# A change to a kernel

A Trainium2 kernel in raw Bass. Each change is traced through the code before it is run; then its result is given, and at the end why.

## The inputs

From the reference program:

~~~python
kernel_name = 'mk_gnn_ffn_d1_gnn_r8_e10ea5'
~~~

The reference program's inputs, by name, type and shape:

~~~text
x: float32 [3750, 256]
src: int32 [120000]
dst: int32 [120000]
edge_type_8: int32 [120000]
L0_gnn_conv_weights: float32 [8, 4, 256, 64]
L0_gnn_attn_l: float32 [8, 4, 64]
L0_gnn_attn_r: float32 [8, 4, 64]
L0_gnn_h_bias: float32 [256]
L0_ffn_Wr: float32 [256, 8]
L0_ffn_br: float32 [8]
L0_ffn_ln_g: float32 [8, 256]
L0_ffn_ln_b: float32 [8, 256]
L0_ffn_W1: float32 [8, 256, 1024]
L0_ffn_b1: float32 [8, 1024]
L0_ffn_W2: float32 [8, 1024, 256]
L0_ffn_b2: float32 [8, 256]
~~~

## The kernel

This version passes the check below. Parts that the changes do not touch are left out, as marked.

~~~python
from contextlib import ExitStack
import numpy as np
import concourse.bass as bass
import concourse.mybir as mybir
F32 = mybir.dt.float32
I32 = mybir.dt.int32
U32 = mybir.dt.uint32
ALU = mybir.AluOpType
ACT = mybir.ActivationFunctionType
AX = mybir.AxisListType
P = 128
N_NODES = 3750
N_EDGES = 120000
D = 256
HEADS = 4
HD = D // HEADS
RELS = 8
EXPERTS = 8
HID = 1024
TILES = -(-N_NODES // P)
ROWS = TILES * P
KD = D // P
KH = HID // P
FW = D + HEADS
UNIT = 128
BLK = 2
EBLOCKS = -(-N_EDGES // (BLK * UNIT))
CHUNK_ROWS = (EBLOCKS + 1) * BLK
PAIRS = EBLOCKS + TILES - 1
GB = 16
GU = GB * BLK
assert GU * HEADS == P
SIZES = [GB] * ((PAIRS - 18) // GB) + [10, 8]
GROUPS = len(SIZES)
BASES = [sum(SIZES[:g]) for g in range(GROUPS)]
assert sum(SIZES) == PAIRS and all(n % 2 == 0 and 0 < n <= GB for n in SIZES)
QUAD = 4
# ... lines 38 to 50 left out
C_ID, C_IOTA, C_MASKU, C_SELH, C_IOTA8, C_MASKB, C_THR, C_NUMBER, C_TILE, C_SELHT, C_TRI, C_HEAD, C_SLOT = (
# ... lines 52 to 71 left out
def pair_numbers():
    n = np.full((GROUPS, GB), PAIRS, np.float32)
    for g in range(GROUPS):
        n[g, :SIZES[g]] = BASES[g] + np.arange(SIZES[g])
    return np.broadcast_to(n.reshape(1, GROUPS * GB), (TILES - 1, GROUPS * GB))
class Chain:
    def __init__(self, eng, sem):
        self.eng, self.sem, self.base, self.n = eng, sem, 0, 0
# ... lines 80 to 88 left out
def mean_var(dve, step, stats, mean, var):
# ... lines 90 to 92 left out
    step(dve.scalar_tensor_tensor(mean, mean, 0.25, mean, ALU.mult, ALU.mult))
    step(dve.scalar_tensor_tensor(var, var, 1.0 / D, mean, ALU.mult, ALU.add))
    step(dve.tensor_tensor(mean, even, odd, ALU.add))
    step(dve.tensor_scalar(mean, mean, 0.5, None, ALU.mult))
def node_stage(nc, sb, x, conv, conv_t, attn, edges, numbers_dram, feats, slots_x, cst_dram):
    with ExitStack() as ctx:
        def t(name, shape, dt=F32):
            return ctx.enter_context(nc.sbuf_tensor(name, shape, dt))
        def sem(name):
            return ctx.enter_context(nc.semaphore(name))
        W = D + 2 * HEADS
        BUFS = 3
        BATCHES = ((0, 6), (6, 18), (18, TILES))
        wext = t("wext", [P, KD, RELS, W])
# ... lines 107 to 118 left out
        last_i = t("last_i", [LBP, LBJ, 1], I32)
# ... lines 120 to 124 left out
        numbers = t("numbers", [steps, GROUPS * GB])
        passed = t("passed", [steps, GROUPS * GB])
        at_pair = t("at_pair", [P, GROUPS, GB])
        row = t("row", [1, GROUPS * GB])
        psF = ctx.enter_context(nc.psum_tensor("psF", [P, BUFS, 2, 512], F32))
        psT = ctx.enter_context(nc.psum_tensor("psT", [P, 512], F32))
        psW = ctx.enter_context(nc.psum_tensor("psW", [P, 512], F32))
        assert GROUPS * GB <= 512
# ... lines 133 to 143 left out
        xs, er_sb, cst, acc = sb["xs"], sb["er"], sb["cst"], sb["acc"]
        ident = cst[:, C_ID:C_ID + P]
        feats_tiles = feats.rearrange("(n r) w -> n (r w)", r=RELS)
        x_tiles = x.rearrange("(t p) f -> p t f", p=P)
        last_of = edges[0:EBLOCKS * BLK].rearrange("(p j k) h c e -> p j k h c e", j=LBJ, k=BLK)[:, :, BLK - 1, 0, 0, UNIT - 1:UNIT]
# ... lines 149 to 151 left out
        def act_done(n):
            return sum(on_act(m) for m in range(n + 1))
        def dve_done(n):
            return n + 1 - act_done(n)
        def evacuate(eng, copy, mine, done, i):
# ... lines 157 to 159 left out
            for n in range(4 * i, 4 * i + 4):
# ... lines 161 to 164 left out
                copy(frow[:, q, 2 * pair:2 * pair + 2], psF[:, n % BUFS, :, 0:FW])
                copy(er_sb[:, i].rearrange("p (h r) -> p r h", r=RELS)[:, 2 * pair:2 * pair + 2],
                     psF[:, n % BUFS, :, FW:W]).then_inc(done, 1)
        with nc.Block() as block:
            @block.sync
            def _(sp):
                sp.dma_start(attn_c[:], attn.rearrange("(k p) a -> p k a", p=P)).then_inc(attn_in, 16)
                sp.dma_start(cst[:], cst_dram).then_inc(cst_in, 16)
# ... lines 173 to 178 left out
                for b, (lo, hi) in enumerate(BATCHES[1:], 1):
# ... lines 180 to 183 left out
                for i in range(TILES):
# ... lines 185 to 189 left out
                    if i == 2:
                        sp.wait_ge(acc_zero, 1)
                        sp.dma_start(slots_x.rearrange("(k p) f -> p k f", p=P),
                                     acc[:, 0:1, 0:D].to_broadcast([P, SLOTS // P, D])).then_inc(slots_zero, 16)
# ... lines 194 to 200 left out
            def _(dve):
# ... lines 202 to 214 left out
                def normalise(i):
                    if i >= 2:
                        dve.wait_ge(xT_ready, i - 1)
                    dve.tensor_scalar(xh[:, i % 2], xs[:, i], mean[:, i:i + 1], rstd[:, i:i + 1],
                                      ALU.subtract, ALU.mult).then_inc(xh_ready, 1)
                def count_blocks():
                    dve.wait_ge(last_in, 32)
                    step(dve.tensor_copy(last_f[:], last_i[:].rearrange("p j o -> p (j o)")))
                    step(dve.tensor_tensor(below[:], last_f[:].unsqueeze(2).to_broadcast([LBP, LBJ, steps]),
                                           cst[0:LBP, C_THR:C_THR + steps].unsqueeze(1).to_broadcast([LBP, LBJ, steps]),
                                           ALU.is_lt))
                    dve.tensor_reduce(belows[:], below[:].rearrange("p j d -> p d j"), AX.X, ALU.add).then_inc(counts_ready, 1)
                def pass_pairs():
                    dve.wait_ge(counted, 1)
                    step(dve.tensor_tensor(stair[:], psW[0:steps, 0:1], cst[0:steps, C_NUMBER:C_NUMBER + 1], ALU.add))
                    dve.tensor_scalar(passed[:], numbers[:], stair[:], None, ALU.is_gt).then_inc(passed_ready, 1)
                def place_pairs():
                    dve.wait_ge(placed, 1)
# ... lines 233 to 238 stand in the diff
                    step(dve.tensor_reduce(sb["tile_of"][:], at_pair[:], AX.X, ALU.add))
                    step(dve.tensor_scalar(sb["tile_off"][:], sb["tile_of"][:], -float(P), None, ALU.mult))
                dve.memset(ones[:], 1.0)
                step(dve.memset(eps[:], EPS))
                dve.wait_ge(cst_in, 16)
                dve.wait_ge(attn_in, 16)
                for k in range(KD):
                    ins = dve.tensor_tensor(attn_d[:, k], attn_c[:, k].unsqueeze(2).to_broadcast([P, RELS * 2, HEADS]),
                                            cst[:, C_HEAD + k * HEADS:C_HEAD + (k + 1) * HEADS].unsqueeze(1).to_broadcast(
                                                [P, RELS * 2, HEADS]), ALU.mult)
# ... lines 249 to 254 left out
                for k in range(KD):
                    ins = dve.tensor_copy(wext[:, k, :, D:W], psW[:, k * 64:(k + 1) * 64].rearrange("p (r c) -> p r c", r=RELS))
# ... lines 257 to 273 left out
            def _(act):
                def deviation(b):
                    lo, hi = BATCHES[b]
                    act.wait_ge(var_ready, b + 1)
                    act.activation(std[:, lo:hi], std[:, lo:hi], ACT.Sqrt, bias=eps[:]).then_inc(std_ready, 1)
                deviation(0)
                deviation(1)
                for i in range(TILES):
                    act.wait_ge(xT_ready, i + 1)
                    act.copy(xT[:, i % 2].rearrange("p k c -> p (k c)"), psT[:, 0:D]).then_inc(xT_copied, 1)
                    if i == 1:
                        deviation(2)
                    evacuate(act, act.copy, on_act, copied_act, i)
            @block.tensor
            def _(pe):
                def turn(i):
                    pe.wait_ge(xh_ready, i + 1)
                    if i >= 1:
                        pe.wait_ge(xT_copied, i)
                    for k in range(KD):
                        ins = pe.transpose(psT[:, k * P:(k + 1) * P], xh[:, i % 2, k * P:(k + 1) * P], ident)
                    ins.then_inc(xT_ready, 1)
                pe.wait_ge(attn_ready, 1)
                pe.wait_ge(wt_in, 16 * KD)
                for k in range(KD):
                    for r in range(RELS):
                        at = k * 64 + r * 2 * HEADS
                        for c in range(KD):
                            ins = pe.matmul(psW[:, at:at + 2 * HEADS], wt[:, c, r, k * P:(k + 1) * P],
# ... lines 303 to 305 left out
                turn(0)
                pe.wait_ge(w_in, 16 * KD)
                pe.wait_ge(w_ready, 1)
                for i in range(TILES):
                    pe.wait_ge(xT_copied, i + 1)
                    for pair in range(4):
# ... lines 312 to 317 left out
                        for j in range(2):
                            for k in range(KD):
                                ins = pe.matmul(psF[:, n % BUFS, j, 0:W], xT[:, i % 2, k], wext[:, k, 2 * pair + j],
                                                start=k == 0, stop=k == KD - 1)
                        ins.then_inc(pair_ready, 1)
                        if pair == 1 and i + 1 < TILES:
                            turn(i + 1)
                    if i == PLAN0 - 2:
                        pe.wait_ge(counts_ready, 1)
                        pe.matmul(psW[0:steps, 0:2], belows[:], ones[:, 0:2], start=True, stop=True).then_inc(counted, 1)
# ... lines 328 to 334 stand in the diff
        def psum(name, shape):
            return ctx.enter_context(nc.psum_tensor(name, shape, F32))
# ... lines 337 to 342 stand in the diff
        selh = cst[:, C_SELH:C_SELH + HEADS]
        selht = cst[0:HEADS, C_SELHT:C_SELHT + P]
        iota8 = cst[:, C_IOTA8:C_IOTA8 + RELS]
        meta = t("meta", [P, 2, 3 * UNIT], I32)
        rows = t("rows", [P, 3, UNIT])
        reset = t("reset", [P, 2, UNIT + 1])
# ... lines 349 to 359 stand in the diff
        seg = t("seg", [P, 2, UNIT])
        dn = t("dn", [P, UNIT])
        spread = t("spread", [P, 5, GU])
        lv = t("lv", [HEADS, 8, GU + 1])
        yz = t("yz", [HEADS, 2, GU])
        first_hot = t("first_hot", [HEADS, P])
        phi_log = t("phi_log", [HEADS, 1])
        phi_diag = t("phi_diag", [HEADS, HEADS])
# ... lines 368 to 375 stand in the diff
        psP = psum("psP", [P, BANKS, 512])
        S_ET, S_LV, S_YZ, S_PHI, S_DT = 0, 128, 288, 352, 356
        SLOTS_Q = GU // QUAD
        LAG = 3
        PQ = QUAD // BLK
# ... lines 381 to 387 stand in the diff
        squared = sem("squared")
        v_step = sem("v_step_edges")
        carrier = sem("carrier")
        edge_rows = edges.rearrange("t h c e -> (t h) (c e)")
        def quads(g):
# ... lines 393 to 398 stand in the diff
            return BASES[g] // PQ if isinstance(g, int) else g * SLOTS_Q
        def landed(g, q):
            if isinstance(g, int):
                return 16 * BLK * sum(SIZES[q:g + 1:2])
            return 8 * BLK * GB * g + 16 * BLK * GB - 8 * BLK * GB * q
        def each_period(eng, body, first, last_loop):
            for g in range(first):
# ... lines 406 to 410 left out
            for g in range(first + 2 * loops, GROUPS):
                body(g, g % 2)
        def there(g):
            return not isinstance(g, int) or 0 <= g < GROUPS
        LAST_LOOP = GROUPS - 4
        with nc.Block() as block:
            @block.sync
            def _(sp):
                def load_meta(g, q):
                    for b in range(GB):
# ... lines 421 to 432 stand in the diff
                def gather_features(g, q, reuse=True):
                    wait_apart(pool, idx_ready, g + 1, carrier)
                    for j in range(quads(g)):
                        if reuse:
                            wait_apart(pool, sum_ready, pairs_before(g - 2) + PQ * j + PQ, carrier)
                        for u in range(j * QUAD, (j + 1) * QUAD):
                            pool.indirect_dma_start(gath[:, q, u], None, feats,
                                                    bass.IndirectOffsetOnAxis(ap=idxT[:, q, u:u + 1], axis=0)).then_inc(gath_in[q], 16)
                each_period(pool, lambda g, q: gather_features(g, q, not isinstance(g, int) or g >= 2), 2, GROUPS - 3)
            @block.vector
            def _(dve):
                step = Chain(dve, v_step)
                def meta_rows(g, q):
                    dve.wait_ge(meta_in[q], 8 * GB * g + 16 * GB - 8 * GB * q)
                    dst, src, typ = (meta[:, q, k * UNIT:(k + 1) * UNIT] for k in range(3))
                    dve.scalar_tensor_tensor(rows[:, 0], src, float(RELS), typ, ALU.mult, ALU.add)
                    dve.tensor_copy(rows[:, 2], typ)
                    dve.tensor_scalar(rows[:, 1], dst, sb["tile_off"][:, bass.ds(g, 1)], None, ALU.add).then_inc(rows_ready, 1)
                    dve.wait_ge(rows_ready, g + 1)
                    dve.tensor_scalar(cat[:, q, 2:4], rows[:, 1, 0:UNIT:UNIT - 1], 64.0, sb["tile_of"][:, bass.ds(g, 1)],
                                      ALU.mult, ALU.add)
                    dve.tensor_copy(cat[:, q, 4:5], rows[:, 1, 0:1])
                    dve.memset(reset[:, q, 0:UNIT + 1:UNIT], 0.0)
                    step(dve.tensor_tensor(reset[:, q, 1:UNIT], rows[:, 1, 1:UNIT], rows[:, 1, 0:UNIT - 1], ALU.not_equal))
                    dve.tensor_scalar(reset[:, q, 1:UNIT], reset[:, q, 1:UNIT], -BIG, None, ALU.mult)
                def meta_columns(g, q):
                    dve.wait_ge(rowsT_ready, g + 1)
                    step(dve.tensor_tensor(typeT[:, q], psS[:, 2 * P:3 * P:HEADS].unsqueeze(2).to_broadcast([P, GU, RELS]),
                                           iota8.unsqueeze(1).to_broadcast([P, GU, RELS]), ALU.is_equal))
                    dve.tensor_copy(idxT[:, q], psS[:, 0:P:HEADS])
                    dve.tensor_scalar(ndlT[:, q], psS[:, P:2 * P:HEADS], -1.0, None, ALU.mult).then_inc(idx_ready, 1)
                def pick_right(g, q):
                    dve.wait_ge(er_done, quads_before(g) + quads(g))
                    all4 = er_all[:].rearrange("p (u h r) -> p u h r", u=GU, r=RELS)
                    step(dve.tensor_tensor(all4, psE[:].rearrange("p b (u h r) -> p (b u) h r", r=RELS, h=HEADS),
                                           typeT[:, q].unsqueeze(2).to_broadcast([P, GU, HEADS, RELS]), ALU.mult))
                    step(dve.tensor_reduce(er_e[:], all4, AX.X, ALU.add))
                def logits(g, q):
# ... lines 471 to 473 left out
                    dve.scalar_tensor_tensor(e_sb[:, 1], e_sb[:, 0], SLOPE, e_sb[:, 0], ALU.mult, ALU.max).then_inc(e_ready, 1)
                def chunk_maxima(g, q):
                    fwd, bwd = reset[:, q, 0:UNIT], reset[:, q, UNIT:0:-1]
                    dve.wait_ge(eT_ready, g + 1)
                    step(dve.tensor_tensor_scan(seg[:, 0], fwd, psS[:, S_ET:S_ET + UNIT], -BIG, ALU.add, ALU.max))
                    step(dve.tensor_tensor_scan(seg[:, 1, ::-1], bwd, seg[:, 0, ::-1], -BIG, ALU.add, ALU.max))
                    step(dve.tensor_copy(cat[:, q, 0:2], seg[:, 1, 0:UNIT:UNIT - 1]))
                    dve.tensor_tensor(spread[:], cat[:, q].unsqueeze(2).to_broadcast([P, 5, GU]),
                                      masku.unsqueeze(1).to_broadcast([P, 5, GU]), ALU.mult).then_inc(spread_ready, 1)
                def chain_maxima(g, q):
# ... lines 484 to 486 left out
                    used = SIZES[g] * BLK if isinstance(g, int) else GU
                    dve.wait_ge(lv_ready, g + 1)
                    step(dve.tensor_copy(k_last[:, 1:GU + 1], kl))
                    dve.tensor_scalar(first_hot[:], iota[0:HEADS, :], fp[:, 0:1], None, ALU.is_equal)
                    step(dve.tensor_tensor(go_on[:, 0:GU], kf, k_last[:, 0:GU], ALU.is_equal))
                    dve.tensor_tensor(single[:, 0:GU], kf, k_last[:, 1:GU + 1], ALU.is_equal)
                    step(dve.tensor_scalar(no_go[:, 0:GU], go_on[:, 0:GU], 1.0, BIG, ALU.subtract, ALU.mult))
                    step(dve.tensor_scalar(single[:, 0:GU], single[:, 0:GU], 1.0, BIG, ALU.subtract, ALU.mult))
# ... lines 495 to 505 left out
                    step(dve.tensor_tensor(phi_log[:], phi_log[:], go_on[:, 0:1], ALU.mult))
                    dve.tensor_scalar(phi_diag[:], ident[0:HEADS, 0:HEADS], phi_log[:], None, ALU.mult).then_inc(yz_ready, 1)
                    dve.tensor_copy(k_last[:, 0:1], k_last[:, used:used + 1])
                    step(dve.tensor_copy(r_last[:, 0:1], r_last[:, used:used + 1]))
                def shifts(g, q):
                    fwd, bwd = reset[:, q, 0:UNIT], reset[:, q, UNIT:0:-1]
                    dve.wait_ge(yzT_ready, g + 1)
                    step(dve.tensor_tensor(yz_all[:], psS[:, S_YZ:S_YZ + 2 * GU].rearrange("p (y u) -> p y u", y=2),
                                           masku.unsqueeze(1).to_broadcast([P, 2, GU]), ALU.mult))
# ... lines 515 to 517 left out
                    dve.tensor_tensor(dn[:], psS[:, S_ET:S_ET + UNIT], seg[:, 1], ALU.subtract).then_inc(dn_ready, 1)
                def load_tiles(g, j):
                    if j >= quads(g):
                        return None
                    at = []
                    for b in range(PQ * j, PQ * j + PQ):
                        d = dve.value_load(pair_tile[0:1, bass.ds(g, 1), b], min_val=0, max_val=TILES - 1)
                        at.append(acc[:, bass.ds(d, 1), :].rearrange("p a w -> p (a w)"))
                    return at
                def scale(g, q, j):
                    if j >= quads(g):
                        return
                    feat = gath[:, q, j * QUAD:(j + 1) * QUAD, 0:D].rearrange("p u (h d) -> p u h d", h=HEADS)
                    alpha = psA[:, j * QUAD * HEADS:(j + 1) * QUAD * HEADS].rearrange("p (u h) -> p u h", h=HEADS)
                    dve.tensor_tensor(feat, feat, alpha.unsqueeze(3).to_broadcast([P, QUAD, HEADS, HD]),
                                      ALU.mult).then_inc(scaled, 1)
                def add(g, j, into):
                    if j >= quads(g):
                        return
                    for b in range(PQ * j, PQ * j + PQ):
                        dve.wait_ge(sum_ready, pairs_before(g) + b + 1)
                        dve.tensor_tensor(into[b % PQ], into[b % PQ], psP[:, b % BANKS, 0:FW], ALU.add).then_inc(sum_used, 1)
                        dve.wait_ge(sum_used, pairs_before(g) + b + 1)
                def carry_over(g, into):
                    dve.tensor_tensor(into[:, D:FW], into[:, D:FW], phi[:], ALU.mult)
                    feat = into[:, 0:D].rearrange("p (h d) -> p h d", h=HEADS)
                    step(dve.tensor_tensor(feat, feat, phi[:].unsqueeze(2).to_broadcast([P, HEADS, HD]), ALU.mult))
# ... lines 545 to 554 left out
                def period(g, q):
                    if not isinstance(g, int) or g == LAST_LOOP + 1:
# ... lines 557 to 563 left out
                    scale(before, 1 - q, 4)
                    chunk_maxima(g, q)
                    add(before, 3, sums3)
                    scale(before, 1 - q, 5)
# ... lines 568 to 570 left out
                    scale(before, 1 - q, 6)
                    scale(before, 1 - q, 7)
# ... lines 573 to 577 left out
                    scale(g, q, 0)
# ... lines 579 to 583 left out
                    scale(g, q, 1)
# ... lines 585 to 588 left out
                    scale(g, q, 2)
                    add(g, 1, sums1)
                    scale(g, q, 3)
                    if there(g + 1):
                        pick_right(g + 1, 1 - q)
                    assert isinstance(g, int) or step.n == STEPS, step.n
                each_period(dve, period, 1, LAST_LOOP)
                last, q = GROUPS - 1, (GROUPS - 1) % 2
                for j in range(2, SLOTS_Q):
                    scale(last, q, j + 2)
                    add(last, j, load_tiles(last, j))
            @block.scalar
            def _(act):
                def one_hot(g, q, j):
                    if j >= quads(g):
                        return
                    if j == 0:
                        act.wait_ge(idx_ready, g + 1)
                    if not isinstance(g, int) or g >= 2:
# ... lines 608 to 630 stand in the diff
                    act.activation(phi[:], psS[:, S_PHI:S_PHI + HEADS], ACT.Exp)
                    act.activation(psA[:, 0:P], psS[:, S_DT:S_DT + P], ACT.Exp)
# ... lines 633 to 639 stand in the diff
                def meta_rows(g):
                    pe.wait_ge(rows_ready, g + 1)
# ... lines 642 to 656 stand in the diff
                    W = RELS * HEADS
                    tables = []
# ... lines 659 to 673 stand in the diff
                            pe.wait_ge(sum_used, pairs_before(g) + b - BANKS + 1)
                        elif not isinstance(g, int) or g > 0:
                            pe.wait_ge(sum_used, pairs_before(g))
                        for u in range(b * BLK, (b + 1) * BLK):
                            ins = pe.matmul(psP[:, b % BANKS, 0:FW], hot[:, q, u], gath[:, q, u],
                                            start=u % BLK == 0, stop=u % BLK == BLK - 1)
                        ins.then_inc(sum_ready, 1)
# ... lines 681 to 696 stand in the diff
                            total(g - 1, 1 - q, s + LAG)
                        else:
                            total(g, q, s - (SLOTS_Q - LAG))
                    slot(0)
                    slot(1)
                    pe.wait_ge(spread_ready, g + 1)
                    pe.matmul(psS[0:HEADS, S_LV:S_LV + 5 * GU], selh, spread[:].rearrange("p k u -> p (k u)"),
                              start=True, stop=True).then_inc(lv_ready, 1)
                    slot(2)
                    pe.wait_ge(yz_ready, g + 1)
                    pe.matmul(psS[:, S_PHI:S_PHI + HEADS], first_hot[:], phi_diag[:], start=True, stop=True)
                    pe.matmul(psS[:, S_YZ:S_YZ + 2 * GU], selht, yz[:].rearrange("p y u -> p (y u)"),
                              start=True, stop=True).then_inc(yzT_ready, 1)
                    slot(3)
                    pe.wait_ge(dn_ready, g + 1)
# ... lines 712 to 718 stand in the diff
def route_stage(nc, sb, bias, wr, br, slots_x):
    with ExitStack() as ctx:
        def t(name, shape, dt=F32):
            return ctx.enter_context(nc.sbuf_tensor(name, shape, dt))
        def sem(name):
            return ctx.enter_context(nc.semaphore(name))
        TE = TILES * EXPERTS
        cst, acc, xs, slot_i, weight = sb["cst"], sb["acc"], sb["xs"], sb["slot_i"], sb["weight"]
        ident = cst[:, C_ID:C_ID + P]
# ... lines 728 to 747 left out
        keep = t("keep", [P, EXPERTS, TILES])
        upto = t("upto", [P, EXPERTS, TILES])
        place = t("place", [P, EXPERTS, TILES])
        need_i = t("need_i", [P, EXPERTS], I32)
# ... lines 752 to 758 left out
        slot_col = t("slot_col", [P, 2, 2], I32)
# ... lines 760 to 771 left out
        def tile(ap, i):
            return ap[:, bass.ds(i, 1), :].rearrange("p a f -> p (a f)")
        with nc.Block() as block:
            @block.sync
            def _(sp):
                sp.dma_start(bias_all[:], bias.to_broadcast([P, D])).then_inc(small_in, 16)
                sp.dma_start(wr_sb[:], wr.rearrange("(k p) e -> p k e", p=P)).then_inc(small_in, 16)
                sp.dma_start(br_all[:], br.to_broadcast([P, EXPERTS])).then_inc(small_in, 16)
            @block.scalar
            def _(act):
                act.wait_ge(var_ready, 1)
                act.activation(std[:], std[:], ACT.Sqrt, bias=eps[:]).then_inc(std_ready, 1)
                with act.Fori(0, TILES // 2) as i:
                    for q in range(2):
                        act.wait_ge(xtT_ready, i * 2 + q + 1)
                        act.copy(xtT[:, q].rearrange("p k c -> p (k c)"), psT[:, q, 0:D]).then_inc(xtT_copied, 1)
                act.wait_ge(var_ready, 2)
                act.activation(std[:], std[:], ACT.Sqrt, bias=eps[:]).then_inc(std_ready, 1)
# ... lines 790 to 792 left out
            def _(pe):
                pe.wait_ge(small_in, 48)
                for i in range(TILES):
# ... lines 796 to 798 left out
                    for k in range(KD):
                        ins = pe.transpose(psT[:, i % 2, k * P:(k + 1) * P], xt[:, i, k * P:(k + 1) * P], ident)
# ... lines 801 to 809 left out
                pe.matmul(psC[:, 0, 0:TE], cst[:, C_TRI:C_TRI + P], counts, start=True, stop=True)
                pe.matmul(psC[:, 1, 0:TE], ones[:], counts, start=True, stop=True).then_inc(counted, 1)
            @block.vector
            def _(dve):
# ... lines 814 to 825 left out
                step(dve.memset(keep[:], 1.0))
                step(dve.memset(keep[:, :, 0:1], 0.0))
# ... lines 828 to 830 left out
                for h in range(HEADS):
                    part = acc[:, :, h * HD:(h + 1) * HD]
                    ins = dve.tensor_tensor(part, part, rden[:, :, h:h + 1].to_broadcast([P, TILES, HD]), ALU.mult)
                step(ins)
                step(dve.tensor_tensor(acc[:, :, 0:D], acc[:, :, 0:D], bias_all[:].unsqueeze(1).to_broadcast([P, TILES, D]), ALU.add))
                step(dve.tensor_tensor(xs[:], xs[:], acc[:, :, 0:D], ALU.add))
                norms(xs, 1)
                with dve.Fori(0, TILES) as i:
                    dve.tensor_scalar(tile(xt, i), tile(xs, i), mean[:, bass.ds(i, 1)], rstd[:, bass.ds(i, 1)],
                                      ALU.subtract, ALU.mult).then_inc(xt_ready, 1)
# ... lines 841 to 844 left out
                step(dve.tensor_tensor(prob[:], psL[:, 0:TE].rearrange("p (t e) -> p t e", e=EXPERTS),
                                       br_all[:].unsqueeze(1).to_broadcast(per), ALU.add))
                step(dve.tensor_reduce(col[:], prob[:], AX.X, ALU.max))
                step(dve.tensor_tensor(prob[:], prob[:], col[:].unsqueeze(2).to_broadcast(per), ALU.subtract))
# ... lines 849 to 852 left out
                step(dve.tensor_tensor(prob[:], prob[:], col[:].unsqueeze(2).to_broadcast(per), ALU.mult))
                iota = cst[:, C_IOTA8:C_IOTA8 + EXPERTS].unsqueeze(1).to_broadcast(per)
                for k, (of, hot) in enumerate(((prob, hot1), (left, hot2))):
                    step(dve.tensor_reduce(top[:, k], of[:], AX.X, ALU.max))
                    step(dve.tensor_tensor(work[:], of[:], top[:, k].unsqueeze(2).to_broadcast(per), ALU.not_equal))
                    step(dve.scalar_tensor_tensor(work[:], work[:], float(EXPERTS), iota, ALU.mult, ALU.add))
                    step(dve.tensor_reduce(col[:], work[:], AX.X, ALU.min))
                    step(dve.tensor_tensor(hot[:], iota, col[:].unsqueeze(2).to_broadcast(per), ALU.is_equal))
                    if k == 0:
                        step(dve.scalar_tensor_tensor(left[:], hot1[:], -2.0, prob[:], ALU.mult, ALU.add))
                step(dve.tensor_tensor(col[:], top[:, 0], top[:, 1], ALU.add))
                step(dve.reciprocal(col[:], col[:]))
                dve.tensor_tensor(weight[:], top[:], col[:].unsqueeze(1).to_broadcast([P, 2, TILES]), ALU.mult)
# ... lines 866 to 869 left out
                step(dve.tensor_tensor_scan(upto[:].rearrange(flat), keep[:].rearrange(flat), psC[:, 1, 0:TE], 0.0, ALU.mult, ALU.add))
                step(dve.tensor_scalar(need[:], upto[:, :, TILES - 1], float(SLOT_TILE - 1), None, ALU.add))
# ... lines 872 to 874 left out
                step(dve.tensor_scalar(need[:], need[:], float(SLOT_TILE), None, ALU.mult))
                step(dve.tensor_tensor_scan(ends[:], ones[:, 0:EXPERTS], need[:], 0.0, ALU.mult, ALU.add))
                step(dve.tensor_tensor(base[:], ends[:], need[:], ALU.subtract))
                step(dve.tensor_tensor(place[:].rearrange(flat), upto[:].rearrange(flat), psC[:, 1, 0:TE], ALU.subtract))
                step(dve.tensor_tensor(place[:].rearrange(flat), place[:].rearrange(flat), psC[:, 0, 0:TE], ALU.add))
                step(dve.tensor_tensor(place[:], place[:], base[:].unsqueeze(2).to_broadcast([P, EXPERTS, TILES]), ALU.add))
                for k, hot in enumerate((hot1, hot2)):
                    step(dve.tensor_tensor(work[:], hot[:], place[:].rearrange("p e t -> p t e"), ALU.mult))
                    step(dve.tensor_reduce(slot_f[:, k], work[:], AX.X, ALU.add))
                step(dve.tensor_copy(slot_i[:], slot_f[:]))
                step(dve.tensor_tensor(done[:], ends[0:1].unsqueeze(1).to_broadcast([1, SLOT_TILES, EXPERTS]),
# ... lines 886 to 889 left out
                def to_send(at, q):
                    dve.tensor_copy(slot_col[:, q], slot_i[:, :, bass.ds(at, 1)].rearrange("p k a -> p (k a)"))
                    dve.tensor_scalar(xn[:, q], tile(xt, at), mean[:, bass.ds(at, 1)], rstd[:, bass.ds(at, 1)],
                                      ALU.subtract, ALU.mult).then_inc(xn_ready, 1)
# ... lines 894 to 909 left out
def expert_stage(nc, sb, experts1, experts2, b2, slots_x, slots_y):
    with ExitStack() as ctx:
        def t(name, shape, dt=F32):
            return ctx.enter_context(nc.sbuf_tensor(name, shape, dt))
        def sem(name):
            return ctx.enter_context(nc.semaphore(name))
# ... lines 916 to 918 left out
        BANKS = 4
        N = SLOT_TILES
        ident = sb["cst"][:, C_ID:C_ID + P]
# ... lines 922 to 953 left out
        with nc.Block() as block:
            @block.sync
            def _(sp):
# ... lines 957 to 961 left out
                def load_first(e, q):
                    sp.dma_start(w1buf[:, q], experts1[bass.ds(e * P, P), :]).then_inc(w1_in[q], 16)
                def load_second(e, q):
                    sp.dma_start(w2buf[:, q], experts2[bass.ds(e * P, P), :]).then_inc(w2_in[q], 16)
                    sp.dma_start(b2_all[:, q], b2[bass.ds(e, 1), :].to_broadcast([P, D])).then_inc(w2_in[q], 16)
# ... lines 967 to 976 left out
                def body(s, q, has_next, has_after):
                    if not isinstance(s, int) or s + 3 < N:
# ... lines 979 to 987 left out
                    sp.dma_start(slots_y[bass.ds(s * SLOT_TILE, SLOT_TILE), :].rearrange("(j p) f -> p j f", p=P),
# ... lines 989 to 993 left out
            def _(pe):
                def turn(s, q, first=False):
                    pe.wait_ge(x_in[q], (s - q) * 8 + 16)
                    if not first:
                        pe.wait_ge(xe_ready, s - 1)
                    for k in range(KD):
                        for j in range(HALVES):
                            ins = pe.transpose(psX[:, q, k * SLOT_TILE + j * P:k * SLOT_TILE + (j + 1) * P],
                                               xrow[:, q, j, k * P:(k + 1) * P], ident)
                    ins.then_inc(xT_ready, 1)
# ... lines 1004 to 1023 left out
                turn(0, 0, first=True)
                turn(1, 1, first=True)
                first_layer(0, 0)
                def body(s, q, has_next, has_after):
                    if has_next:
                        first_layer(s + 1, 1 - q)
                    if has_after:
                        turn(s + 2, q)
# ... lines 1032 to 1034 left out
            def _(act):
                act.sem_inc(h_used, H_CREDIT)
                def body(s, q, has_next, has_after):
                    act.wait_ge(y_copied, s * HALVES - HALVES + Y_CREDIT)
                    for m in range(KH):
                        if m % MG == 0:
                            act.wait_ge(h_ready, s * GROUPS_H + m // MG + 1)
                        act.activation(hT[:, q, m], psH[:, bank(q, m // MG), (m % MG) * SLOT_TILE:(m % MG + 1) * SLOT_TILE],
                                       ACT.Gelu, bias=w1buf[:, q, E1_B1 + m:E1_B1 + m + 1]).then_inc(h_used, 1)
                each_tile(act, body)
            @block.vector
            def _(dve):
# ... lines 1047 to 1049 left out
                def affine(s, q, first=False):
# ... lines 1051 to 1054 left out
                    for k in range(KD):
                        ins = dve.tensor_scalar(xeT[:, q, k], psX[:, q, k * SLOT_TILE:(k + 1) * SLOT_TILE],
                                                w1buf[:, q, E1_G + k:E1_G + k + 1], w1buf[:, q, E1_B + k:E1_B + k + 1],
                                                ALU.mult, ALU.add)
# ... lines 1059 to 1070 left out
def combine_stage(nc, sb, slots_y, out):
    with ExitStack() as ctx:
        xs, weight = sb["xs"], sb["weight"]
        slot_col = ctx.enter_context(nc.sbuf_tensor("slot_col_c", [P, 4, 2], I32))
# ... lines 1075 to 1082 left out
        with nc.Block() as block:
            @block.gpsimd
            def _(pool):
                with pool.Fori(0, WHOLE) as i:
                    for q in range(2):
                        at = i * 2 + q
                        pool.wait_ge(summed, at + 1)
                        pool.tensor_copy(slot_col[:, q], sb["slot_i"][:, :, bass.ds(at, 1)].rearrange(
                            "p k a -> p (k a)")).then_inc(copied, 1)
                        wait_apart(pool, copied, at + 1, carrier)
                        for k in range(2):
                            pool.indirect_dma_start(ys[:, q, k], None, slots_y, bass.IndirectOffsetOnAxis(
                                ap=slot_col[:, q, k:k + 1], axis=0)).then_inc(landed[q], 16)
            @block.vector
            def _(dve):
                dve.sem_inc(summed, 2)
                with dve.Fori(0, WHOLE) as i:
                    for q in range(2):
                        at = i * 2 + q
                        row = xs[:, bass.ds(at, 1), :].rearrange("p a f -> p (a f)")
                        dve.wait_ge(landed[q], i * 32 + 32)
                        dve.scalar_tensor_tensor(row, ys[:, q, 0], weight[:, 0, bass.ds(at, 1)], row,
                                                 ALU.mult, ALU.add).then_inc(half, 1)
                        dve.wait_ge(half, at + 1)
                        dve.scalar_tensor_tensor(row, ys[:, q, 1], weight[:, 1, bass.ds(at, 1)], row,
                                                 ALU.mult, ALU.add).then_inc(summed, 1)
            @block.sync
            def _(sp):
                with sp.Fori(0, TILES) as i:
                    sp.wait_ge(summed, i + 3)
                    sp.dma_start(out[bass.ds(i * P, P), :], xs[:, bass.ds(i, 1), :].rearrange("p a f -> p (a f)")).then_inc(stored, 16)
                sp.wait_ge(stored, 16 * TILES)
def build(nc, ins, out):
    feats = nc.dram_tensor("feats", (ROWS * RELS, FW), F32, kind="Internal").ap()
    slots_x = nc.dram_tensor("slots_x", (SLOTS, D), F32, kind="Internal").ap()
    slots_y = nc.dram_tensor("slots_y", (SLOTS, D), F32, kind="Internal").ap()
    with ExitStack() as ctx:
        def keep(name, shape, dt=F32):
            return ctx.enter_context(nc.sbuf_tensor(name, shape, dt))
        sb = {
            "cst": keep("cst", [P, C_W]),
            "xs": keep("xs", [P, TILES, D]),
            "er": keep("er", [P, TILES, RELS * HEADS]),
            "acc": keep("acc", [P, TILES, FW]),
            "tile_of": keep("tile_of", [P, GROUPS]),
# ... lines 1128 to 1140 stand in the diff
def kernel(x, src, dst, edge_type_8, L0_gnn_conv_weights, L0_gnn_attn_l, L0_gnn_attn_r, L0_gnn_h_bias, L0_ffn_Wr,
           L0_ffn_br, L0_ffn_ln_g, L0_ffn_ln_b, L0_ffn_W1, L0_ffn_b1, L0_ffn_W2, L0_ffn_b2):
    import concourse.bacc as bacc
    from concourse.bass_utils import run_bass_kernel_spmd
    def padded(a, rows, fill=0):
        a = np.asarray(a)
        return np.concatenate([a, np.full((rows - a.shape[0],) + a.shape[1:], fill, a.dtype)])
    def chunks(a, fill):
        return padded(a, CHUNK_ROWS * UNIT, fill).reshape(CHUNK_ROWS, UNIT)
    def columns(a, chunk):
        return np.asarray(a).reshape(EXPERTS, chunk, P).transpose(0, 2, 1)
    w1 = np.asarray(L0_ffn_W1).reshape(EXPERTS, KD, P, HID).transpose(0, 2, 1, 3).reshape(EXPERTS, P, KD * HID)
    w2 = np.asarray(L0_ffn_W2).reshape(EXPERTS, KH, P, D).transpose(0, 2, 1, 3).reshape(EXPERTS, P, KH * D)
    experts1 = np.concatenate([w1, columns(L0_ffn_ln_g, KD), columns(L0_ffn_ln_b, KD), columns(L0_ffn_b1, KH)], 2)
# ... lines 1155 to 1160 stand in the diff
            RELS * 2, D).T,
        "bias": np.asarray(L0_gnn_h_bias).reshape(1, D),
        "wr": np.asarray(L0_ffn_Wr),
        "br": np.asarray(L0_ffn_br).reshape(1, EXPERTS),
        "experts1": experts1.reshape(EXPERTS * P, E1_W),
        "experts2": w2.reshape(EXPERTS * P, KH * D),
        "b2": np.asarray(L0_ffn_b2),
        "consts": constants(),
# ... lines 1169 to 1172 left out
    ins = {name: nc.dram_tensor(f"in_{name}", a.shape, mybir.dt.from_np(a.dtype), kind="ExternalInput").ap()
           for name, a in arrays.items()}
    out = nc.dram_tensor("out", (ROWS, D), F32, kind="ExternalOutput").ap()
# ... lines 1176 to 1178 left out
~~~

## The check

Each version is built for the chip and then run in the instruction-level simulator with its race detector on. The run must end, and the outputs must be finite and agree with the reference within bounds. A version can fail by a data race, a semaphore race, a deadlock, NaN or inf, wrong values, a read of memory that it has not written, or a refusal by the build. The simulator fills memory that was never written with NaN and refuses most reads of bytes that still belong to an earlier tile. The race detector takes semaphore waits and drains, with what follows from them, as order. Queue order serves between TensorE's matmuls and transposes, except in the row-tile case below; on another engine it does not order a compute instruction's write after an earlier compute instruction's read, whatever the distance. It also counts as data races, when nothing orders them, two engines on one PSUM bank and 32-partition quadrant, reads included; two matmuls from different row tiles of one tiling mode into one bank and quadrant; and two Pool instructions in which different Q7 cores both read or both write the same 16 partitions, the cores being counted from each operand's start partition. A wait on an engine's compute instruction covers its earlier compute instructions. Most reads of SBUF or PSUM bytes last written under another tensor's name are refused, padding included.

## Change 1, to the kernel above

~~~diff
--- before.py
+++ after.py
@@ -233,6 +233,9 @@
                     flat = sb["pair_tile"][:].rearrange("p g b -> p (g b)")
                     dve.tensor_copy(flat, psW[0:1, 0:GROUPS * GB])
                     step(dve.tensor_tensor(row[:], numbers[0:1], psW[0:1, 0:GROUPS * GB], ALU.subtract))
+                    dve.tensor_copy(sb["pair_block"][:].rearrange("p g b -> p (g b)"), row[:])
+                    dve.tensor_scalar(sb["pair_node"][:], psW[:, 0:GROUPS * GB], float(P), cst[:, C_NUMBER:C_NUMBER + 1],
+                                      ALU.mult, ALU.add)
                     dve.tensor_scalar(sb["pair_row"][:].rearrange("p g b -> p (g b)"), row[:], float(BLK * HEADS), None, ALU.mult)
                     step(dve.tensor_tensor(at_pair[:], psW[:, 0:GROUPS * GB].rearrange("p (g b) -> p g b", b=GB),
                                            cst[:, C_MASKB:C_MASKB + GB].unsqueeze(1).to_broadcast([P, GROUPS, GB]), ALU.mult))
@@ -328,7 +331,7 @@
                     if i == PLAN0:
                         pe.wait_ge(passed_ready, 1)
                         pe.matmul(psW[:, 0:GROUPS * GB], ones[0:steps, :], passed[:], start=True, stop=True).then_inc(placed, 1)
-def edge_stage(nc, sb, edges, feats):
+def edge_stage(nc, sb, edges, dsts, feats):
     with ExitStack() as ctx:
         def t(name, shape, dt=F32):
             return ctx.enter_context(nc.sbuf_tensor(name, shape, dt))
@@ -337,6 +340,7 @@
         def sem(name):
             return ctx.enter_context(nc.semaphore(name))
         cst, acc, er_sb, pair_tile, pair_row = sb["cst"], sb["acc"], sb["er"], sb["pair_tile"], sb["pair_row"]
+        pair_block, pair_node = sb["pair_block"], sb["pair_node"]
         ident = cst[:, C_ID:C_ID + P]
         iota = cst[:, C_IOTA:C_IOTA + P]
         masku = cst[:, C_MASKU:C_MASKU + GU]
@@ -349,11 +353,12 @@
         cat = t("cat", [P, 2, 5])
         idxT = t("idxT", [P, 2, GU], I32)
         ndlT = t("ndlT", [P, 2, GU])
-        square = t("square", [P, 2, QUAD, P])
         typeT = t("typeT", [P, 2, GU, RELS])
         gath = t("gath", [P, 2, GU, FW])
         hot = t("hot", [P, 2, GU, P])
         hotT = t("hotT", [P, 2, QUAD * P])
+        RING = 4
+        dst_all = t("dst_all", [P, RING, QUAD * P], I32)
         er_all = t("er_all", [P, GU * RELS * HEADS])
         er_e = t("er_e", [P, GU, HEADS])
         e_sb = t("e_sb", [P, 2, P])
@@ -368,8 +373,7 @@
         yz_all = t("yz_all", [P, 2, GU])
         yz_col = t("yz_col", [P, 2])
         phi = t("phi", [P, HEADS])
-        BANKS = 3
-        psOT = psum("psOT", [P, 512])
+        BANKS = 4
         psE = psum("psE", [P, 2, 512])
         psS = psum("psS", [P, 512])
         psA = psum("psA", [P, 512])
@@ -381,7 +385,8 @@
         meta_in = [sem("meta_in0"), sem("meta_in1")]
         gath_in = [sem("gath_in0"), sem("gath_in1")]
         rows_ready, rowsT_ready, idx_ready = sem("rows_ready"), sem("rowsT_ready"), sem("idx_ready")
-        hot_ready, hotT_ready, hotT_copied, er_done = sem("hot_ready"), sem("hotT_ready"), sem("hotT_copied"), sem("er_done")
+        dst_in = [sem(f"dst_in{k}") for k in range(4)]
+        hot_ready, squaredT, hotT_ready, er_done = sem("hot_ready"), sem("squaredT"), sem("hotT_ready"), sem("er_done")
         e_ready, eT_ready, spread_ready, lv_ready = sem("e_ready"), sem("eT_ready"), sem("spread_ready"), sem("lv_ready")
         yz_ready, yzT_ready, dn_ready, dnT_ready = sem("yz_ready"), sem("yzT_ready"), sem("dn_ready"), sem("dnT_ready")
         exp_ready, scaled, sum_ready, sum_used = sem("exp_ready"), sem("scaled"), sem("sum_ready"), sem("sum_used")
@@ -393,6 +398,8 @@
             if not isinstance(g, int):
                 return SLOTS_Q
             return SIZES[g] // PQ if 0 <= g < GROUPS else 0
+        def place(g, j, n):
+            return (quads_before(g) + j if isinstance(g, int) else j) % n
         def pairs_before(g):
             return BASES[g] if isinstance(g, int) else g * GB
         def quads_before(g):
@@ -421,12 +428,28 @@
                         r = sp.value_load(pair_row[0:1, bass.ds(g, 1), b], min_val=0, max_val=(CHUNK_ROWS - BLK) * HEADS)
                         sp.dma_start(meta[b * BLK * HEADS:(b + 1) * BLK * HEADS, q],
                                      edge_rows[bass.ds(r, BLK * HEADS), :]).then_inc(meta_in[q], 16)
+                def load_dst(g, j):
+                    if j >= quads(g):
+                        return
+                    blocks = [sp.value_load(pair_block[0:1, bass.ds(g, 1), b], min_val=0, max_val=EBLOCKS)
+                              for b in range(PQ * j, PQ * j + PQ)]
+                    if j >= RING or not isinstance(g, int) or g > 0:
+                        sp.wait_ge(squaredT, PQ * (quads_before(g) + j - RING + 1))
+                    for b, r in enumerate(blocks):
+                        sp.dma_start(dst_all[:, place(g, j, RING), b * BLK * P:(b + 1) * BLK * P],
+                                     dsts[bass.ds(r, 1), :].to_broadcast([P, BLK * UNIT])).then_inc(dst_in[place(g, j, RING)], 16)
                 load_meta(0, 0)
                 load_meta(1, 1)
+                for j in range(SLOTS_Q):
+                    load_dst(0, j)
                 def period(g, q):
+                    for j in range(SLOTS_Q // 2):
+                        load_dst(g + 1, j)
                     if there(g + 2):
                         sp.wait_ge(rows_ready, g + 1)
                         load_meta(g + 2, q)
+                    for j in range(SLOTS_Q // 2, SLOTS_Q):
+                        load_dst(g + 1, j)
                 each_period(sp, period, 1, LAST_LOOP)
             @block.gpsimd
             def _(pool):
@@ -608,23 +631,32 @@
                         act.wait_ge(sum_ready, pairs_before(g - 2) + PQ * j + PQ)
                     for k in range(QUAD):
                         u = j * QUAD + k
-                        ins = act.activation(square[:, j % 2, k], iota, ACT.Square, bias=ndlT[:, q, u:u + 1])
+                        ins = act.activation(hot[:, q, u], iota, ACT.Square, bias=ndlT[:, q, u:u + 1])
                     ins.then_inc(squared, 1)
                     act.wait_ge(squared, quads_before(g) + j + 1)
-                    act.activation(hot[:, q, j * QUAD:(j + 1) * QUAD], square[:, j % 2], ACT.Relu, bias=1.0,
+                    act.activation(hot[:, q, j * QUAD:(j + 1) * QUAD], hot[:, q, j * QUAD:(j + 1) * QUAD], ACT.Relu, bias=1.0,
                                    scale=-1.0).then_inc(hot_ready, 1)
-                def copy(g, j):
+                def turned(g, j):
                     if j >= quads(g):
                         return
-                    act.wait_ge(hotT_ready, quads_before(g) + j + 1)
-                    act.copy(hotT[:, j % 2], psOT[:]).then_inc(hotT_copied, 1)
+                    act.wait_ge(dst_in[place(g, j, RING)], 16 * PQ * (dst_rounds(g, j) + 1))
+                    if j >= 2 or not isinstance(g, int) or g > 0:
+                        act.wait_ge(er_done, quads_before(g) + j - 1)
+                    for k in range(PQ):
+                        at = slice(k * BLK * P, (k + 1) * BLK * P)
+                        act.activation(hotT[:, place(g, j, 2), at], dst_all[:, place(g, j, RING), at], ACT.Square, scale=-1.0,
+                                       bias=pair_node[:, bass.ds(g * GB + PQ * j + k, 1)]).then_inc(squaredT, 1)
+                    act.wait_ge(squaredT, PQ * (quads_before(g) + j + 1))
+                    act.activation(hotT[:, place(g, j, 2)], hotT[:, place(g, j, 2)], ACT.Relu, bias=1.0, scale=-1.0).then_inc(hotT_ready, 1)
+                def dst_rounds(g, j):
+                    if not isinstance(g, int):
+                        return g * (SLOTS_Q // RING) + j // RING
+                    return (quads_before(g) + j) // RING
                 def both(g, q, js):
                     for j in js:
+                        turned(g, j)
                         one_hot(g, q, j)
-                        if j:
-                            copy(g, j - 1)
                 both(0, 0, range(SLOTS_Q))
-                copy(0, SLOTS_Q - 1)
                 def period(g, q):
                     both(g + 1, 1 - q, range(5))
                     act.wait_ge(dnT_ready, g + 1)
@@ -633,7 +665,6 @@
                     act.activation(gath[:, q, :, D:FW], psS[:, S_DT:S_DT + P].rearrange("p (u h) -> p u h", h=HEADS),
                                    ACT.Exp).then_inc(exp_ready, 1)
                     both(g + 1, 1 - q, range(5, SLOTS_Q))
-                    copy(g + 1, SLOTS_Q - 1)
                 each_period(act, period, 1, LAST_LOOP)
             @block.tensor
             def _(pe):
@@ -642,15 +673,6 @@
                     for k in range(3):
                         ins = pe.transpose(psS[:, k * P:(k + 1) * P], rows[:, k], ident)
                     ins.then_inc(rowsT_ready, 1)
-                def turn(g, q, j):
-                    if j >= quads(g):
-                        return
-                    pe.wait_ge(hot_ready, quads_before(g) + j + 1)
-                    if j or not isinstance(g, int) or g > 0:
-                        pe.wait_ge(hotT_copied, quads_before(g) + j)
-                    for k in range(QUAD):
-                        ins = pe.transpose(psOT[:, k * P:(k + 1) * P], hot[:, q, j * QUAD + k], ident)
-                    ins.then_inc(hotT_ready, 1)
                 def right_logits(g, j):
                     if not 0 <= j < quads(g):
                         return
@@ -659,15 +681,16 @@
                     for b in range(PQ * j, PQ * j + PQ):
                         d = pe.value_load(pair_tile[0:1, bass.ds(g, 1), b], min_val=0, max_val=TILES - 1)
                         tables.append(er_sb[:, bass.ds(d, 1), :].rearrange("p a c -> p (a c)"))
-                    pe.wait_ge(hotT_copied, quads_before(g) + j + 1)
+                    pe.wait_ge(hotT_ready, quads_before(g) + j + 1)
                     for k in range(QUAD):
                         u = j * QUAD + k
-                        ins = pe.matmul(psE[:, u * W // 512, u * W % 512:u * W % 512 + W], hotT[:, j % 2, k * P:(k + 1) * P],
+                        ins = pe.matmul(psE[:, u * W // 512, u * W % 512:u * W % 512 + W], hotT[:, place(g, j, 2), k * P:(k + 1) * P],
                                         tables[k // BLK], start=True, stop=True)
                     ins.then_inc(er_done, 1)
                 def total(g, q, j):
                     if j >= quads(g):
                         return
+                    pe.wait_ge(hot_ready, quads_before(g) + j + 1)
                     pe.wait_ge(scaled, quads_before(g) + j + 1)
                     for b in range(PQ * j, PQ * j + PQ):
                         if b >= BANKS:
@@ -681,16 +704,13 @@
                 meta_rows(0)
                 meta_rows(1)
                 for j in range(SLOTS_Q):
-                    turn(0, 0, j)
-                    right_logits(0, j - 1)
-                right_logits(0, SLOTS_Q - 1)
+                    right_logits(0, j)
                 def period(g, q):
                     def slot(s):
-                        turn(g + 1, 1 - q, s)
                         if s == 0:
                             pe.wait_ge(e_ready, g + 1)
                             pe.transpose(psS[:, S_ET:S_ET + P], e_sb[:, 1], ident).then_inc(eT_ready, 1)
-                        right_logits(g + 1, s - 1)
+                        right_logits(g + 1, s)
                         if s == 5 and there(g + 2):
                             meta_rows(g + 2)
                         if s < SLOTS_Q - LAG:
@@ -712,7 +732,6 @@
                     pe.transpose(psS[:, S_DT:S_DT + P], dn[:], ident).then_inc(dnT_ready, 1)
                     for s in range(4, SLOTS_Q):
                         slot(s)
-                    right_logits(g + 1, SLOTS_Q - 1)
                 each_period(pe, period, 1, LAST_LOOP)
                 for j in range(LAG, SLOTS_Q):
                     total(GROUPS - 1, (GROUPS - 1) % 2, j)
@@ -1128,13 +1147,15 @@
             "tile_off": keep("tile_off", [P, GROUPS]),
             "pair_tile": keep("pair_tile", [1, GROUPS, GB], I32),
             "pair_row": keep("pair_row", [1, GROUPS, GB], I32),
+            "pair_block": keep("pair_block", [1, GROUPS, GB], I32),
+            "pair_node": keep("pair_node", [P, GROUPS * GB]),
             "slot_i": keep("slot_i", [P, 2, TILES], I32),
             "weight": keep("weight", [P, 2, TILES]),
             "expert_of": keep("expert_of", [1, SLOT_TILES], I32),
         }
         node_stage(nc, sb, ins["x"], ins["conv"], ins["conv_t"], ins["attn"], ins["edges"], ins["numbers"], feats, slots_x,
                    ins["consts"])
-        edge_stage(nc, sb, ins["edges"], feats)
+        edge_stage(nc, sb, ins["edges"], ins["dsts"], feats)
         route_stage(nc, sb, ins["bias"], ins["wr"], ins["br"], slots_x)
         expert_stage(nc, sb, ins["experts1"], ins["experts2"], ins["b2"], slots_x, slots_y)
         combine_stage(nc, sb, slots_y, out)
@@ -1155,6 +1176,7 @@
     arrays = {
         "x": padded(x, ROWS),
         "edges": np.repeat(np.stack([chunks(dst, ROWS), chunks(src, 0), chunks(edge_type_8, 0)], 1)[:, None], HEADS, 1),
+        "dsts": chunks(dst, ROWS).reshape(-1, BLK * UNIT),
         "conv": np.asarray(L0_gnn_conv_weights).transpose(2, 0, 1, 3).reshape(D, RELS * D),
         "conv_t": np.asarray(L0_gnn_conv_weights).transpose(1, 3, 0, 2).reshape(D, RELS * D),
         "attn": np.stack([np.asarray(L0_gnn_attn_l).reshape(RELS, D), np.asarray(L0_gnn_attn_r).reshape(RELS, D)], 1).reshape(
~~~

### Trace

1. Hunks in order.
 - `place_pairs`: two DVE writes, `pair_block` (from `row`) and `pair_node` [128,512] (from `psW`, `cst` C_NUMBER).
 - `edge_stage` gains `dsts`; `square` goes; `dst_all` [128,4,512] I32 comes.
 - `psOT` goes, `BANKS` 3 to 4.
 - Semaphores: `hotT_copied` out; `squaredT` and `dst_in[0..3]` in.
 - `place(g,j,n)` helper.
 - SP: `load_dst`, after `load_meta` in the prologue and around it in each period.
 - ACT: squares go into `hot` in place; `turned` builds `hotT` from `dst_all`; `copy` goes.
 - PE: `turn` goes; `right_logits(g+1, s)` moves one slot earlier; `total` waits `hot_ready`.
 - Host: `dsts`; in `build`: `pair_block`, `pair_node`.

2. Constants. EBLOCKS = 469, TILES = 30, PAIRS = 498, SIZES = thirty 16s, then 10 and 8; GROUPS = 32. Quads per group are 8, except 5 for group 30 and 4 for group 31. LAST_LOOP = 28.

3. Space. Edge stage tensors: gath 66560, hot 32768, dst_all 8192, hotT 4096, er_all 4096, meta 3072, typeT 2048 and the small ones, together 129788 bytes. Persistent ones: xs 30720, acc 31200, er 3840, four pair tables 8192, the rest near 900, about 74850. That gives 204.6 kB plus `cst`, whose width is left out; the named columns suggest about 2.7 kB. Around 207.4 kB against about 212,800 bytes, so it fits. The node stage grows by 4096 and cannot be summed. PSUM: 4 + 2 + 1 + 1 = 8 banks, as before.

4. `place_pairs`. `row` is complete through the preceding `step`. `pair_node` has one PSUM tensor input and an SBUF pointer scalar, both legal on VectorE. `psW[:, 0:512]` is written on all 128 partitions by the matmul with `ones[0:steps, :]`. The later `step` covers both new writes, and the stage ends before SP or ACT reads them. Does C_NUMBER hold the partition index on all 128 rows? Pair n has tile = count of stairs below n, and stair d needs offset d-1 on partition d-1, so rows 0..28 hold the index. The constants' lines are left out; a fault there is not shown.

5. Values. `pair_node` = 128*tile + p. `turned` forms (node - dst)^2, at most 3840^2 = 14745600, below 2^24 and exact; Relu(1 - x) gives 1 only for equality. Padding dst is 3840, above any node 3839, so 0. Block r of `dsts` is chunks 2r and 2r+1, the same edges as the eight rows of `edge_rows` from 8r. The quad's four units map to `tables[k // BLK]`. Padding pairs have block 498 - 29 = 469, inside the 470 rows and `max_val=EBLOCKS`.

6. `dst_all` ring. Quad n uses slot n % 4 with two DMAs, 32 counts. In the loop 8g is a multiple of 4, so `j % 4` agrees. Wait: n=0 32; n=5 64 on slot 1; group 31 j=0, n=245, slot 1, 32*(61+1)=1984. SP waits `squaredT >= 2*(n-3)`, so quad n-4 has been read before its slot is refilled. Only one round is in flight per semaphore, and the wait needs both DMAs in full, as the Trainium skill's DMA page demands. No semaphore race here.

7. `hotT`. Slot n % 2; Square waits `er_done >= n-1`, that is quad n-2 consumed. For g=1, j=0: 7. The Relu waits `squaredT >= 2(n+1)`. PE reads after `hotT_ready >= n+1`. Closed at both ends.

8. `hot` in place. The wait on `sum_ready` for group g-2 precedes the first Square; `act.wait_ge(squared, ...)` precedes Relu. The removed `turn` held PE's wait on `hot_ready` ahead of `total`; `pe.wait_ge(hot_ready, quads_before(g) + j + 1)` replaces it.

9. `psE`. `right_logits(g+1,0)` now runs in slot 0. Does it overwrite what `pick_right(g)` reads? In slot 0 `pe.wait_ge(e_ready, g + 1)` stands before it, and `logits(g)` increments that after `pick_right(g)`. Ordered.

10. `psP`. b >= 4 waits for pair b-4 used; b < 4 waits for the whole previous group. DVE reads `b % BANKS` with the same constant.

11. Deadlock. SP period g: `load_dst(g+1,0..3)` needs quads (g,4..7) squared in ACT period g-1. That needs `er_done` of (g,5), which PE issues in slot 5 before `meta_rows(g+1)`. That group's meta is loaded in SP period g-1, which needs only ACT period g-2. `load_dst(g+1,4)` needs (g+1,0), available. ACT quad 4 needs PE slot 2; after `dnT_ready`, quad 5 needs slot 3. `one_hot(g+1,j)` needs `total(g-1,j)`, slot j-3, always earlier than `right_logits(g+1,j+1)`. Prologue: `load_dst(0,7)` needs quad 3 only. No cycle.

12. Waits lost with `turn` and `copy`: `psS`. PE's `meta_rows(g+2)` in slot 5 writes columns 0:384 while ACT's exponentials read 352:484. Usually `right_logits(g+1,5)` waits `hotT_ready` of quad 5, which ACT issues after the exponentials. In period 29 group 30 has 5 quads, so that call returns. Formerly `right_logits(30,4)` in slot 5 waited for `copy(30,4)`, issued after the exponentials; now it sits in slot 4. What remains is `pe.wait_ge(rows_ready, 32)`. DVE's `meta_rows(31)` overwrites `reset[:, q]` and `cat[:, q]`, so it follows `shifts(29)`. `scale` has no wait inside, so the `exp_ready` wait must precede `scale(g, q, 0)`, in lines 573 to 577. Whether `meta_rows` stands after that wait is in left-out lines. If it does, the write is ordered; if it stands between, there is a bank race. Unresolved from the print.

13. Other uses of the lost waits. `ndlT[:, q]` rewritten for g+2: `hotT_ready` of (g+1,4) or (g+1,5) already follows ACT's `one_hot(g)`. `psA` is rewritten after `dnT_ready`, which follows `scale(before, 1 - q, 7)`. Both ordered. DVE step counts in the edge stage are unchanged.

14. Weighing. Rings, indices and values check on printed lines. The riskiest access is PE's `meta_rows(31)` on `psS` in period 29, closed only if DVE's row work follows its `exp_ready` wait, the likelier layout since both must lie late in the period. The new `dst_all` ring is closed by `sp.wait_ge(squaredT, ...)`. The forecast is a pass, with a data race as the main alternative.

Verdict before the run: it passes the check (chance of passing: 72 in 100).

### Result

The version passed the check. It also gave the right result on a Trainium2 chip.

## Why change 1 passed

A near version failed with a data race:

~~~text
RaceCondition: Single-core race (core 0)
READ(hotT) without proper synchronization with prior op WRITE(hotT) which is Activation instruction #2220, but this READ is only synchronized with Activation instructions through #2211.
Prior Instruction I-8431 : ACT Activation wait:S[er_done]>=244 out=[dt.float32@hotT_set:[[1024, 128], [1, 256]]] in=[dt.int32@dst_all_set:[[2048, 128], [1, 256]], dt.float32@pair_node_set+496:[[512, 128], [1, 1]], -1, 0] func=ActivationFunctionType.Square  update:S[squaredT]++1
[cut]
~~~

From that version to this one (the hunks that bear on the fault; one other is left out):

~~~diff
--- before.py
+++ after.py
@@ -399,4 +399,6 @@
                 return SLOTS_Q
             return SIZES[g] // PQ if 0 <= g < GROUPS else 0
+        def place(g, j, n):
+            return (quads_before(g) + j if isinstance(g, int) else j) % n
         def pairs_before(g):
             return BASES[g] if isinstance(g, int) else g * GB
@@ -639,17 +640,17 @@
                     if j >= quads(g):
                         return
-                    act.wait_ge(dst_in[j % RING], 16 * PQ * (dst_rounds(g, j) + 1))
+                    act.wait_ge(dst_in[place(g, j, RING)], 16 * PQ * (dst_rounds(g, j) + 1))
                     if j >= 2 or not isinstance(g, int) or g > 0:
                         act.wait_ge(er_done, quads_before(g) + j - 1)
                     for k in range(PQ):
                         at = slice(k * BLK * P, (k + 1) * BLK * P)
-                        act.activation(hotT[:, j % 2, at], dst_all[:, j % RING, at], ACT.Square, scale=-1.0,
+                        act.activation(hotT[:, place(g, j, 2), at], dst_all[:, place(g, j, RING), at], ACT.Square, scale=-1.0,
                                        bias=pair_node[:, bass.ds(g * GB + PQ * j + k, 1)]).then_inc(squaredT, 1)
                     act.wait_ge(squaredT, PQ * (quads_before(g) + j + 1))
-                    act.activation(hotT[:, j % 2], hotT[:, j % 2], ACT.Relu, bias=1.0, scale=-1.0).then_inc(hotT_ready, 1)
+                    act.activation(hotT[:, place(g, j, 2)], hotT[:, place(g, j, 2)], ACT.Relu, bias=1.0, scale=-1.0).then_inc(hotT_ready, 1)
                 def dst_rounds(g, j):
                     if not isinstance(g, int):
                         return g * (SLOTS_Q // RING) + j // RING
-                    return sum(len(range(j % RING, quads(k), RING)) for k in range(g)) + j // RING
+                    return (quads_before(g) + j) // RING
                 def both(g, q, js):
                     for j in js:
@@ -684,5 +685,5 @@
                     for k in range(QUAD):
                         u = j * QUAD + k
-                        ins = pe.matmul(psE[:, u * W // 512, u * W % 512:u * W % 512 + W], hotT[:, j % 2, k * P:(k + 1) * P],
+                        ins = pe.matmul(psE[:, u * W // 512, u * W % 512:u * W % 512 + W], hotT[:, place(g, j, 2), k * P:(k + 1) * P],
                                         tables[k // BLK], start=True, stop=True)
                     ins.then_inc(er_done, 1)
~~~

The weakest place is the two-slot `hotT` ring where group 30 (5 quads) meets group 31. Its last quad is number 244, and quad (31,0) is number 245. `turned` waits `er_done >= quads_before(g) + j - 1`. For (31,0) that is 244, so quads 0 to 243 have been consumed and 244 may still be in use. The wait is sound only if the slot alternates with the running quad number. `place` gives 245 % 2 = 1, whose last user is quad 243; quad 244 sits in slot 0.

The near version indexed `hotT[:, j % 2]`: (30,4) and (31,0) both took slot 0. Its message fits. The Square waits `er_done>=244`, its bias sits at `pair_node` +496 = 31*16, and it writes 256 columns at offset 0. The reader is likely the `right_logits(30, 4)` matmul, since the message names no reading instruction. Full groups have 8 quads, so the two indexings agree until the short group.

`right_logits` uses the same `place(g, j, 2)`, so writer and reader agree. The deciding rule, that a slot may be rewritten only once its last reader is ordered before the write (here by ACT's wait on `er_done`), comes from the code's wait arithmetic and the message.

The trace in hindsight. Step 7 decided it: slot n % 2 with `er_done >= n-1` means quad n-2 is consumed. It tried only g=1 (value 7), not the 244/245 boundary, but its general form covers that.

Step 11 has one wrong detail: "needs `total(g-1,j)`, slot j-3". That holds for j of 3 to 7; for j of 0 to 2 the call is in period g-1, slot j+5. This is earlier still, so its conclusion stands.

Step 3 rested on the unseen `cst` width, step 4 on unseen constants, and step 12 on unseen lines of the vector period. The passing run settles that the build fits, that the values agree, and that no `psS` race was reported. It does not show which unseen line orders `psS`.

To carry over. When a ring of buffers runs on through groups of unequal length, check at the boundary after a group whose length is not a multiple of the slot count that the slot index and the wait count use the same running number, or that the wait covers the slot's last user in another way, as `psP`'s wait for the whole previous group does. Writer and reader must share that index.
